# A change to a kernel

A Trainium2 kernel in raw Bass. Each change is traced through the code before it is run; then its result is given, and at the end why.

## The inputs

From the reference program:

~~~python
kernel_name = 'mk_seq_postln_d1_jaxref_r4_3dbb13'
~~~

The reference program's inputs, by name, type and shape:

~~~text
L0_attn_u: float32 [2, 2048, 256]
L0_attn_in_proj_w: float32 [256, 1288]
L0_attn_conv_weight: float32 [768, 1, 4]
L0_attn_conv_bias: float32 [768]
L0_attn_dt_bias: float32 [8]
L0_attn_A_log: float32 [8]
L0_attn_D_param: float32 [8]
L0_attn_norm_weight: float32 [512]
L0_attn_out_proj_w: float32 [512, 256]
L0_ffn_Wr: float32 [256, 8]
L0_ffn_W1: float32 [8, 256, 1024]
L0_ffn_b1: float32 [8, 1024]
L0_ffn_W2: float32 [8, 1024, 256]
L0_ffn_b2: float32 [8, 256]
~~~

## The kernel

This version passes the check below. Parts that the changes do not touch are left out, as marked.

~~~python
from contextlib import ExitStack
import numpy as np
import concourse.bass as bass
from concourse import mybir
ALU = mybir.AluOpType
ACT = mybir.ActivationFunctionType
AX = mybir.AxisListType.X
F32 = mybir.dt.float32
I32 = mybir.dt.int32
F32R = mybir.dt.float32r
HI_BITS = -(1 << 12)
P = 128
NB, L, D = 2, 2048, 256
DI, NS, NH, HD = 512, 128, 8, 64
TAPS = 4
NPROJ = 2 * DI + 2 * NS + NH
XT_TILES = (DI + 2 * NS) // P
XD_TILES = DI // P
NE, FF = 8, 1024
EPS = 1e-5
T = NB * L
NC = T // P
BLOCKS = T // P + NE - 1
LATE = 3
KD, KF, KI = D // P, FF // P, DI // P
M_ID, M_LE, M_GT, M_LT = range(4)
N_MASKS = 4
CW = N_MASKS * P + BLOCKS + NE + NC + P
ARENA = 50900
FILLS = 7
CONV = (TAPS - 1) * XT_TILES
SP_STEPS = 19
PARTS = [(0, NC // 2 - NB), (NC // 2 - NB, NC)]
ROUTE_ONEHOT = 8
def constants():
    k, m = np.arange(P)[:, None], np.arange(P)[None, :]
    masks = [k == m, k <= m, k > m, k < m]
    c, rest = np.zeros((P, CW), np.float32), N_MASKS * P
    for n, mask in enumerate(masks):
        c[:, n * P:(n + 1) * P] = mask
    c[:, rest:rest + BLOCKS] = np.arange(BLOCKS)
    c[:, rest + BLOCKS:rest + BLOCKS + NE] = NE - np.arange(NE)
    chunk = np.arange(NC)
    c[:, rest + BLOCKS + NE:CW - P] = (chunk % NB) * L + (chunk // NB) * P + k + 1
    c[:, CW - P:] = np.arange(P)
    return c
def wait(eng, sem, n):
    if not isinstance(n, int) or n > 0:
        eng.wait_ge(sem, n)
def settled(eng, turns):
    eng.sem_inc(turns, 1)
def edge(eng, sem, c, n):
    if isinstance(c, int):
        wait(eng, sem, n)
def on(c):
    return not isinstance(c, int) or 0 <= c < NC
def mamba_steps(eng, step, first):
    peeled, lag = 8, 6
    for t in range(first, peeled):
        step(t, t % 2)
    with eng.Fori(peeled // 2, NC // 2 - 1) as j:
        for par in range(2):
            step(2 * j + par, par)
    for t in range(NC - 2, NC + lag):
        step(t, t % 2)
def pre_steps(eng, pair_step, part_step):
    quads = NC // NB // 4
    for pair in range(4):
        pair_step(pair, pair, 0)
    for part in range(2):
        with eng.Fori(max(1, part * quads // 2), (part + 1) * quads // 2) as q:
            for r in range(4):
                pair_step(4 * q + r, r, part)
        part_step(part)
def block_steps(eng, step, first, last, before=None):
    for i in range(first, 8):
        step(i, i % 4, None)
    tail = (BLOCKS - 2) // 4 * 4
    with eng.Fori(2, tail // 4) as j:
        held = before(j) if before else None
        for r in range(4):
            step(4 * j + r, r, held)
    for i in range(tail, last):
        step(i, i % 4, None)
def build(nc, u, in_proj_w, conv_w, conv_b, dt_bias, a_log, d_param, norm_w, out_proj_w,
          wr, w1, b1, w2, b2, consts, out):
    x1_rows = nc.dram_tensor("x1_rows", [T + 1, D], F32, kind="Internal").ap()
    ctx = ExitStack()
    with ctx:
        wsize = KD * FF + KF * D
        wtotal = NE * wsize
        arena = ctx.enter_context(nc.sbuf_tensor("arena", [P, ARENA], F32))
        one_pass = ctx.enter_context(nc.sbuf_tensor("one_pass", [P, 2 * NH * P + P], F32R))
# ... lines 94 to 96 left out
        def carve(*shape):
            n = int(np.prod(shape))
            v = arena[:, at[0]:at[0] + n]
            at[0] += n
            if len(shape) == 2:
                v = v.rearrange("p (a b) -> p a b", a=shape[0])
            elif len(shape) == 3:
                v = v.rearrange("p (a b c) -> p a b c", a=shape[0], b=shape[1])
            return v
        w1_sb = arena[:, 0:NE * KD * FF].rearrange("p (e k f) -> p e k f", e=NE, k=KD)
        w2_sb = arena[:, NE * KD * FF:wtotal].rearrange("p (e k d) -> p e k d", e=NE, k=KF)
        at[0] = wtotal
        cst = carve(CW)
        masks = cst[:, 0:N_MASKS * P].rearrange("p (n m) -> p n m", n=N_MASKS)
        ident = masks[:, M_ID, :]
        iota_blk = cst[:, N_MASKS * P:N_MASKS * P + BLOCKS]
        prio = cst[:, N_MASKS * P + BLOCKS:N_MASKS * P + BLOCKS + NE]
        ids1 = cst[:, N_MASKS * P + BLOCKS + NE:CW - P]
        iota_slot = cst[:, CW - P:CW]
        ones = carve(P)
        half_neg = carve(2)
        logits = carve(NC, NE)
        wr_sb = carve(KD, NE)
        zrow = carve(D)
        persistent_end = at[0]
        b1_rep = carve(NE, FF)
        b2_rep = carve(NE, D)
        idx_f = carve(BLOCKS)
        idx_z = carve(BLOCKS)
        idx_i = carve(BLOCKS).bitcast(I32)
        prob_blk = carve(BLOCKS)
        eb_f = carve(BLOCKS)
        eb_i = carve(BLOCKS).bitcast(I32)
        idx_col = [carve(1).bitcast(I32) for _ in range(4)]
        idx_out = [carve(1).bitcast(I32) for _ in range(4)]
        temp_start = at[0]
        xg = [carve(D) for _ in range(4)]
        yo = [carve(D) for _ in range(4)]
        xgT = [carve(KD, P) for _ in range(2)]
        hp = [carve(FF) for _ in range(2)]
        hT = carve(KF, P)
        st2 = [carve(6) for _ in range(2)]
        mv2 = [carve(2) for _ in range(2)]
        rstd2 = [carve(2) for _ in range(2)]
        assert at[0] <= ARENA
        at[0] = temp_start
        lt = carve(NC, NE)
        ex = carve(NC, NE)
        onehot = carve(NC, NE)
        pref = [carve(NC, NE) for _ in range(2)]
        small = carve(16, NC)
        GT = 4
        oh_slot = [carve(GT, P) for _ in range(2)]
# ... lines 150 to 209 left out
        bank = [ctx.enter_context(nc.psum_tensor(f"bank{n}", [P, 512], F32)) for n in range(8)]
        def sem(name):
            return ctx.enter_context(nc.semaphore(name))
# ... lines 213 to 215 left out
        s_early = sem("early_experts_loaded")
        s_late = sem("late_experts_loaded")
        s_zrow = sem("zero_row_stored")
        s_fill = sem("fills_done")
# ... lines 220 to 233 left out
        s_ures = [sem(f"u_res_loaded{n}") for n in range(2)]
        s_x1st = [sem(f"x1_stored{n}") for n in range(2)]
        q_table = sem("table_touched")
        q_ut, q_ute = sem("u_and_x1_transposed"), sem("uT_and_x1T_ready")
# ... lines 238 to 242 left out
        q_ub, q_seg, q_exp, q_m = sem("a_mask_ready"), sem("segment_sums"), sem("decay_ready"), sem("m_ready")
        q_xdt, q_xdd, q_xd = sem("xdt_ready"), sem("xdd_ready"), sem("xD_ready")
        q_y, q_yv, q_sq = sem("y_products"), sem("y_steps"), sem("y_squared")
        q_st, q_sd, q_s = sem("state_product"), sem("state_decayed"), sem("state_updated")
        q_rms, q_yt, q_yte = sem("rms_steps"), sem("y_transposed"), sem("yT_ready")
        q_op, q_r, q_rstd, q_x1 = sem("out_product"), sem("residual_steps"), sem("rstd_steps"), sem("x1_ready")
        q_lg, q_lge = sem("logit_product"), sem("logits_ready")
        s_rv, s_rx, s_rp, s_ohs, s_inv = (sem("route_steps"), sem("route_exp"), sem("route_products"),
                                          sem("onehots_ready"), sem("slots_product"))
        s_route = sem("routing_done")
        g_idx, g_x = sem("gather_index_ready"), [sem(f"rows_gathered{n}") for n in range(4)]
        g_xt, g_xte = sem("xg_transposed"), sem("xgT_ready")
        g_w1, g_hb, g_h = sem("w1_product"), sem("h_biased"), sem("h_ready")
        g_ht, g_hte, g_w2 = sem("h_transposed"), sem("hT_ready"), sem("w2_product")
        g_r, g_rs, g_y = sem("block_residual_steps"), sem("block_rstd_steps"), sem("block_rows_ready")
        g_oidx, g_out = sem("scatter_index_ready"), [sem(f"rows_scattered{n}") for n in range(4)]
        def chunk_rows(c, par):
            return (c - par) * (P // 2) + par * L
        def heads(all_chunks, c, n=HD):
            return (all_chunks[:, bass.ds(c, 1), :].rearrange("p o h -> p (o h)").unsqueeze(2)
                    .broadcast_to([P, NH, n]))
        block = ctx.enter_context(nc.Block())
        @block.sync
        def _(sp):
            in_proj = in_proj_w.rearrange("(k p) n -> p k n", p=P)
            sp.dma_start(w_in[:, :, NPROJ - NH:], in_proj[:, :, NPROJ - NH:]).then_inc(s_param, 16)
            sp.dma_start(cst, consts).then_inc(s_const, 16)
            sp.dma_start(dtb_row, dt_bias.partition_broadcast(P)).then_inc(s_param, 16)
            sp.dma_start(negA, a_log.partition_broadcast(P)).then_inc(s_param, 16)
            def load_pair(pair, r, part):
                wait(sp, s_pre_t, pair - 3)
                sp.dma_start(pre_u[r], u[:, bass.ds(pair * P, P), :].rearrange("b p d -> p b d")).then_inc(s_pre_u[r], 16)
            pre_steps(sp, load_pair, lambda part: None)
            sp.dma_start(w_in[:, :, 0:NPROJ - NH], in_proj[:, :, 0:NPROJ - NH]).then_inc(s_param2, 16)
            sp.dma_start(w_out[:, :, :], out_proj_w.rearrange("(k p) n -> p k n", p=P)).then_inc(s_param2, 16)
            sp.dma_start(nw_col, norm_w).then_inc(s_param2, 16)
            sp.dma_start(cw_sb[:, :, :], conv_w).then_inc(s_param2, 16)
            sp.dma_start(cb_sb, conv_b).then_inc(s_param2, 16)
            sp.dma_start(d_row, d_param.partition_broadcast(P)).then_inc(s_param2, 16)
            sp.dma_start(wr_sb[:, :, :], wr.rearrange("(k p) e -> p k e", p=P)).then_inc(s_param2, 16)
            sp.wait_ge(s_fill, 1)
            sp.dma_start(x1_rows[T:T + 1, :], zrow[0:1, :]).then_inc(s_zrow, 16)
            def step(t, par):
                if on(t - 5):
                    wait(sp, q_x1, t - 4)
                    settled(sp, s_sp_turns)
                    sp.dma_start(x1_rows[bass.ds(chunk_rows(t - 5, 1 - par), P), :], u_res[1 - par]
                                 ).then_inc(s_x1st[1 - par], 16)
                if on(t + 2):
                    wait(sp, q_ut, t + 1)
                    c = t + 2
                    sp.dma_start(u_in[par], u[par, bass.ds((c - par) * (P // 2), P), :]).then_inc(s_uin[par], 16)
                c, p = t - 3, 1 - par
                if on(c):
                    if not isinstance(t, int) or t >= 5:
                        wait(sp, q_ut, t + 2)
                    wait(sp, s_x1st[p], 8 * (c - 2 - p) + 16)
                    settled(sp, s_sp_turns)
                    sp.dma_start(u_res[p], u[p, bass.ds((c - p) * (P // 2), P), :]).then_inc(s_ures[p], 16)
            mamba_steps(sp, step, -2)
            sp.wait_ge(q_lge, NC)
            sp.wait_ge(q_s, NC)
            sp.wait_ge(q_x1, NC)
            sp.wait_ge(q_sq, NC)
            for e in range(NE - LATE, NE):
                sp.dma_start(w1_sb[:, e, :, :], w1[e].rearrange("(k p) f -> p k f", p=P)).then_inc(s_late, 16)
                sp.dma_start(w2_sb[:, e, :, :], w2[e].rearrange("(k p) d -> p k d", p=P)).then_inc(s_late, 16)
            sp.dma_start(b1_rep[:, :, :].rearrange("p e f -> p (e f)"),
                         b1.rearrange("e f -> (e f)").partition_broadcast(P)).then_inc(s_late, 16)
            sp.dma_start(b2_rep[:, :, :].rearrange("p e f -> p (e f)"),
                         b2.rearrange("e f -> (e f)").partition_broadcast(P)).then_inc(s_late, 16)
        @block.gpsimd
        def _(pool):
            pool.memset(zrow, 0.0).then_inc(s_fill, 1)
            pool.memset(ones, 1.0).then_inc(s_fill, 1)
            pool.memset(half_neg, -0.5).then_inc(s_fill, 1)
            pool.memset(state[0][:, :, :], 0.0).then_inc(s_fill, 1)
            pool.memset(state[1][:, :, :], 0.0).then_inc(s_fill, 1)
            for par in range(2):
                pool.memset(xbc[par][:, :, 0:TAPS - 1], 0.0).then_inc(s_fill, 1)
            pool.wait_ge(s_fill, FILLS)
# ... lines 324 to 328 left out
            def step(t, par):
# ... lines 330 to 357 left out
                if on(c):
                    wait(pool, q_r, 3 * c + 3)
                    wait(pool, q_x1, c - 1)
                    settled(pool, s_pool_turns)
                    pool.tensor_scalar(rstd[:, p:p + 1], mv[p][:, 1:2], EPS, None, ALU.add).then_inc(q_rstd, 1)
                    wait(pool, q_rstd, 2 * c + 1)
                    pool.tensor_tensor(rstd[:, p:p + 1], rstd[:, p:p + 1], half_neg[:, 0:1], ALU.pow
# ... lines 365 to 368 left out
            for par in range(2):
                pool.wait_ge(s_x1st[par], 16 * NC // 2)
            limit_in, limit_out = T, T - 1
            def bstep(i, r, held):
                ok = lambda k: not isinstance(k, int) or 0 <= k < BLOCKS
                if ok(i + 2):
                    c, q = i + 2, (r + 2) % 4
                    wait(pool, g_y, c - 3)
                    pool.tensor_copy(idx_col[q], idx_i[:, bass.ds(c, 1)]).then_inc(g_idx, 1)
                    wait(pool, g_idx, c + 1)
                    settled(pool, s_pool_turns)
                    pool.indirect_dma_start(xg[q], None, x1_rows[:, :],
                                            bass.IndirectOffsetOnAxis(ap=idx_col[q], axis=0),
                                            bounds_check=limit_in, oob_is_err=False).then_inc(g_x[q], 16)
                if ok(i - 1):
                    c, q = i - 1, (r - 1) % 4
                    p = (r - 1) % 2
                    wait(pool, g_r, 4 * c + 4)
                    wait(pool, g_y, c - 1)
                    settled(pool, s_pool_turns)
                    pool.tensor_scalar(rstd2[p][:, 0:1], mv2[p][:, 1:2], EPS, None, ALU.add).then_inc(g_rs, 1)
                    wait(pool, g_rs, 2 * c + 1)
                    pool.tensor_tensor(rstd2[p][:, 1:2], rstd2[p][:, 0:1], half_neg[:, 0:1], ALU.pow
                                       ).then_inc(g_rs, 1)
                if ok(i - 2):
                    c, q = i - 2, (r - 2) % 4
                    wait(pool, g_out[q], 4 * (c - q))
                    pool.tensor_copy(idx_out[q], idx_i[:, bass.ds(c, 1)]).then_inc(g_oidx, 1)
                    wait(pool, g_oidx, c + 1)
                    wait(pool, g_y, c + 1)
                    settled(pool, s_pool_turns)
                    pool.indirect_dma_start(out, bass.IndirectOffsetOnAxis(ap=idx_out[q], axis=0), yo[q], None,
                                            bounds_check=limit_out, oob_is_err=False).then_inc(g_out[q], 16)
# ... lines 402 to 405 left out
        def _(pe):
            pe.wait_ge(s_const, 16)
            pe.wait_ge(s_param, 48)
            def transposes(pair, r):
                pe.wait_ge(s_pre_u[r], 4 * (pair - r) + 16)
                wait(pe, s_pre_ev, pair - 1)
                for b in range(NB):
                    for k in range(KD):
                        mm = pe.transpose(bank[r % 2][:, (b * KD + k) * P:(b * KD + k + 1) * P],
                                          pre_u[r][:, b, k * P:(k + 1) * P], ident)
                mm.then_inc(s_pre_t, 1)
            def products(pair, r, part):
                pe.wait_ge(s_pre_ev, pair + 1)
                for b in range(NB):
                    for k in range(KD):
                        mm = pe.matmul(bank[(2, 6)[part]][:, bass.ds(pair * (NB * NH) + b * NH, NH)],
                                       pre_uT[r % 2][:, b * KD + k, :], w_in[:, k, NPROJ - NH:NPROJ],
                                       start=(k == 0), stop=(k == KD - 1))
                mm.then_inc(s_pre_dt, 1)
            def pre_pair(pair, r, part):
                transposes(pair, r)
                if not isinstance(pair, int) or pair > 0:
                    products(pair - 1, (r - 1) % 4, part)
            def pre_part(part):
                if part == 1:
                    products(NC // NB - 1, 3, part)
            pre_steps(pe, pre_pair, pre_part)
            def turn(c, behind):
                return min(c + behind, NC) if isinstance(c, int) else c + behind
            def u_and_x1(t, par):
                if on(t + 1) or on(t - 5):
# ... lines 437 to 448 left out
                    mm.then_inc(q_ut, 1)
            def channels(t, par):
                c, p = t, par
                if on(c):
                    wait(pe, q_ute, c + 1)
                    wait(pe, q_tap, c)
                    for m in range(XT_TILES):
                        lo = DI + m * P
                        for k in range(KD):
                            mm = pe.matmul(bank[m // 3][:, (m % 3) * P:(m % 3 + 1) * P], w_in[:, k, lo:lo + P],
                                           uT[p][:, k, :], start=(k == 0), stop=(k == KD - 1))
                    mm.then_inc(q_inx, 1)
# ... lines 461 to 474 left out
            def step(t, par):
# ... lines 476 to 534 left out
                if on(c):
# ... lines 536 to 539 left out
                    for k in range(KI):
                        mm = pe.transpose(bank[2][:, k * P:(k + 1) * P], yf[:, k * P:(k + 1) * P], ident)
                    mm.then_inc(q_yt, 1)
                c, p = t - 2, par
# ... lines 544 to 554 left out
            pe.matmul(bank[1][:, 0:NC * NE], ones, flat(onehot), start=True, stop=True).then_inc(s_rp, 1)
            for g in range(NC // GT):
                pe.wait_ge(s_ohs, 3 + g + 1)
                for c in range(GT * g, GT * g + GT):
                    mm = pe.matmul(bank[2][:, 0:2 * BLOCKS], oh_slot[g % 2][:, c % GT, :], oh_blk[:, :, c, :],
                                   start=(c == 0), stop=(c == NC - 1))
                mm.then_inc(s_inv, 1)
            pe.wait_ge(s_route, 1)
            pe.wait_ge(s_early, 32 * (NE - LATE))
            pe.wait_ge(s_late, 32 * LATE + 32)
            def experts(j):
                return [pe.value_load(eb_i[0:1, bass.ds(4 * j + r, 1)], min_val=0, max_val=NE - 1)
                        for r in range(-1, 4)]
            def bstep(i, r, held):
                ok = lambda k: not isinstance(k, int) or 0 <= k < BLOCKS
                def expert(k, n):
                    if held is not None:
                        return held[n + 1]
                    return pe.value_load(eb_i[0:1, k:k + 1], min_val=0, max_val=NE - 1)
                if ok(i + 1):
                    c, q, p = i + 1, (r + 1) % 4, (r + 1) % 2
                    wait(pe, g_x[q], 4 * (c - q) + 16)
                    wait(pe, g_xte, c)
                    for k in range(KD):
                        mm = pe.transpose(bank[0][:, k * P:(k + 1) * P], xg[q][:, k * P:(k + 1) * P], ident)
                    mm.then_inc(g_xt, 1)
                if ok(i - 1):
                    c, p = i - 1, (r - 1) % 2
                    wait(pe, g_h, 2 * c + 2)
                    wait(pe, g_hte, 2 * c)
                    for k in range(KF):
                        mm = pe.transpose(bank[3 + k // 4][:, (k % 4) * P:(k % 4 + 1) * P],
                                          hp[p][:, k * P:(k + 1) * P], ident)
                    mm.then_inc(g_ht, 1)
                if ok(i):
                    c, p = i, r % 2
                    wait(pe, g_xte, c + 1)
                    wait(pe, g_hb, 2 * (c - 1))
                    e = expert(c, r)
                    for n in range(2):
                        for k in range(KD):
                            mm = pe.matmul(bank[(1, 6)[p] + n][:, :], xgT[p][:, k, :],
                                           w1_sb[:, bass.ds(e, 1), k, n * 512:(n + 1) * 512]
                                           .rearrange("p o f -> p (o f)"), start=(k == 0), stop=(k == KD - 1))
                        mm.then_inc(g_w1, 1)
                if ok(i - 1):
                    c, p = i - 1, (r - 1) % 2
                    wait(pe, g_hte, 2 * c + 2)
                    wait(pe, g_r, 4 * (c - 1) + 1)
                    e = expert(c, r - 1)
                    for k in range(KF):
                        mm = pe.matmul(bank[5][:, 0:D], hT[:, k, :], w2_sb[:, bass.ds(e, 1), k, :]
                                       .rearrange("p o d -> p (o d)"), start=(k == 0), stop=(k == KF - 1))
                    mm.then_inc(g_w2, 1)
            block_steps(pe, bstep, -1, BLOCKS + 1, experts)
        @block.scalar
        def _(act):
            act.wait_ge(s_param, 48)
            act.activation(negA, negA, ACT.Exp).then_inc(s_negA, 1)
            def pre_pair(pair, r, part):
                act.wait_ge(s_pre_t, pair + 1)
                wait(act, s_pre_dt, pair - 1)
                act.copy(pre_uT[r % 2].rearrange("p k t -> p (k t)"), bank[r % 2][:, :]).then_inc(s_pre_ev, 1)
            def pre_part(part):
                lo, hi = PARTS[part]
                act.wait_ge(s_sp, 1 + SP_STEPS * part + 2)
                act.activation(dta[:, lo:hi, :], dta[:, lo:hi, :], ACT.Exp, scale=-1.0).then_inc(s_spx, 1)
            pre_steps(act, pre_pair, pre_part)
            act.wait_ge(q_ut, 1)
            act.copy(uT[0].rearrange("p k t -> p (k t)"), bank[0][:, 0:D]).then_inc(q_ute, 1)
            act.wait_ge(s_sums, 1)
            flat = lambda v: v.rearrange("p c h -> p (c h)")
# ... lines 627 to 631 left out
            def step(t, par):
                if isinstance(t, int) and t < NE - LATE:
                    act.dma_start(w1_sb[:, t, :, :], w1[t].rearrange("(k p) f -> p k f", p=P)).then_inc(s_early, 16)
                    act.dma_start(w2_sb[:, t, :, :], w2[t].rearrange("(k p) d -> p k d", p=P)).then_inc(s_early, 16)
                if on(t):
                    wait(act, q_table, t)
# ... lines 638 to 659 left out
                if on(c):
                    wait(act, q_xt, c + 1)
                    wait(act, q_xdt, c - 1)
                    wait(act, q_xd, c - 1)
                    act.copy(x_sb[p].rearrange("p h d -> p (h d)"), bank[4][:, :]).then_inc(q_xte, 1)
                    wait(act, q_bc, c + 1)
                    wait(act, q_st, c - 1)
                    wait(act, q_cbm, c + 1)
                    act.copy(b_sb[p], bank[7][:, 0:P]).then_inc(q_be, 1)
                c, p = t - 1, 1 - par
                if on(c):
# ... lines 671 to 680 left out
                if on(t + 1) or on(t - 5):
                    wait(act, q_ut, t + 2)
                    if on(t - 5):
                        wait(act, q_lg, t - 5)
                        mm = act.copy(x1T.rearrange("p k t -> p (k t)"), bank[0][:, D:2 * D])
                    if on(t + 1):
                        mm = act.copy(uT[1 - par].rearrange("p k t -> p (k t)"), bank[0][:, 0:D])
                    mm.then_inc(q_ute, 1)
                c, p = t - 3, 1 - par
                if on(c):
                    wait(act, q_yt, c + 1)
                    wait(act, q_op, c)
                    act.copy(yT.rearrange("p k t -> p (k t)"), bank[2][:, :]).then_inc(q_yte, 1)
                c, p = t, par
                if on(c):
                    wait(act, q_conv, CONV * c + CONV)
                    wait(act, q_y, c - 1)
                    act.activation(xs[p], cv[p], ACT.Silu).then_inc(q_silx, 1)
            mamba_steps(act, step, 0)
            act.wait_ge(s_rv, 2)
            act.activation(ex, lt, ACT.Exp).then_inc(s_rx, 1)
            act.wait_ge(s_route, 1)
            def bstep(i, r, held):
                ok = lambda k: not isinstance(k, int) or 0 <= k < BLOCKS
                if ok(i + 1):
                    c, p = i + 1, (r + 1) % 2
                    wait(act, g_xt, c + 1)
                    wait(act, g_w1, 2 * (c - 1))
                    act.copy(xgT[p].rearrange("p k t -> p (k t)"), bank[0][:, 0:D]).then_inc(g_xte, 1)
                if ok(i - 1):
                    c, p = i - 1, (r - 1) % 2
                    wait(act, g_ht, c + 1)
                    wait(act, g_w2, c)
                    for n in range(2):
                        act.copy(hT[:, 4 * n:4 * n + 4, :].rearrange("p k t -> p (k t)"), bank[3 + n][:, :]).then_inc(g_hte, 1)
                if ok(i):
                    c, p = i, r % 2
                    for n in range(2):
                        wait(act, g_hb, 2 * c + n + 1)
                        act.activation(hp[p][:, n * 512:(n + 1) * 512], hp[p][:, n * 512:(n + 1) * 512],
                                       ACT.Gelu).then_inc(g_h, 1)
            block_steps(act, bstep, -1, BLOCKS + 1)
        @block.vector
        def _(dve):
            n = [0]
            def sp_step(ins):
                n[0] += 1
                ins.then_inc(s_sp, 1)
                dve.wait_ge(s_sp, n[0])
            dve.wait_ge(s_negA, 1)
            sp_step(dve.tensor_scalar(negA, negA, -1.0, None, ALU.mult))
            for part, (lo, hi) in enumerate(PARTS):
                psum_dt = bank[(2, 6)[part]][:, lo * NH:hi * NH].rearrange("p (c h) -> p c h", h=NH)
                x, e, d, q, s, dt, a = (v[:, lo:hi, :] for v in (dtx, dta, dts, dtq, dtp, dt_all, a_all))
                row = lambda v: v.unsqueeze(1).broadcast_to([P, hi - lo, NH])
                dve.wait_ge(s_pre_dt, hi // NB)
                sp_step(dve.tensor_tensor(x, psum_dt, row(dtb_row), ALU.add))
                sp_step(dve.scalar_tensor_tensor(out=e, in0=x, scalar=-1.0, in1=x, op0=ALU.mult, op1=ALU.max))
                dve.wait_ge(s_spx, part + 1)
                sp_step(dve.tensor_scalar(d, e, 2.0, None, ALU.add))
                sp_step(dve.reciprocal(d, d))
                sp_step(dve.tensor_tensor(d, d, e, ALU.mult))
                sp_step(dve.tensor_tensor(q, d, d, ALU.mult))
                sp_step(dve.tensor_scalar(s, q, 1.0 / 19, None, ALU.mult))
                for k in range(17, 1, -2):
                    sp_step(dve.scalar_tensor_tensor(out=s, in0=s, scalar=1.0 / k, in1=q, op0=ALU.add, op1=ALU.mult))
                sp_step(dve.scalar_tensor_tensor(out=s, in0=s, scalar=1.0, in1=d, op0=ALU.add, op1=ALU.mult))
                sp_step(dve.tensor_scalar(x, x, 0.0, None, ALU.max))
                sp_step(dve.scalar_tensor_tensor(out=dt, in0=s, scalar=2.0, in1=x, op0=ALU.mult, op1=ALU.add))
                sp_step(dve.tensor_tensor(a, dt, row(negA), ALU.mult))
            assert n[0] == 1 + 2 * SP_STEPS, n[0]
            dve.tensor_scalar(a_hi.bitcast(I32), a_all.bitcast(I32), HI_BITS, None, ALU.bitwise_and).then_inc(s_split, 1)
            dve.wait_ge(s_split, 1)
            dve.tensor_tensor(a_lo, a_all, a_hi, ALU.subtract).then_inc(s_split, 1)
            dve.tensor_copy(mask_gt, masks[:, M_GT, :]).then_inc(s_split, 1)
            dve.wait_ge(s_param2, 112)
            for k in range(KI):
                mm = dve.tensor_scalar(w_out[:, k, :], w_out[:, k, :], nw_col[:, k:k + 1], None, ALU.mult)
            mm.then_inc(s_wout, 1)
            dve.wait_ge(s_sumx, 2)
# ... lines 761 to 764 left out
            def step(t, par):
                def taps(c, p, k):
                    wait(dve, q_conv, CONV * c + XT_TILES * k) if k else wait(dve, q_tap, c + 1)
                    for m in range(XT_TILES):
                        dve.scalar_tensor_tensor(out=cv[p][:, m, :], in0=xbc[p][:, m, k:k + P],
                                                 scalar=cw_sb[:, m, k:k + 1], in1=cv[p][:, m, :], op0=ALU.mult,
                                                 op1=ALU.add).then_inc(q_conv, 1)
                if on(t):
                    taps(t, par, 0)
# ... lines 774 to 798 left out
                if on(r):
# ... lines 800 to 803 left out
                    dve.scalar_tensor_tensor(out=u_res[p], in0=bank[3][:, 0:D], scalar=rms[:, p:p + 1], in1=u_res[p],
                                             op0=ALU.mult, op1=ALU.add).then_inc(q_r, 1)
                if on(c):
                    wait(dve, q_yv, 4 * c + 1)
                    dve.tensor_tensor(y[p], bank[5][:, :].rearrange("p (h d) -> p h d", h=NH), y[p],
                                      ALU.add).then_inc(q_yv, 1)
                if on(r):
                    wait(dve, q_r, 3 * r + 1)
                    dve.bn_stats(bst[p], u_res[p]).then_inc(q_r, 1)
                if on(c):
                    wait(dve, q_yv, 4 * c + 2)
                    wait(dve, q_xd, c + 1)
                    dve.tensor_tensor(y[p], y[p], xD[p], ALU.add).then_inc(q_yv, 1)
                if on(r):
                    wait(dve, q_r, 3 * r + 2)
# ... lines 819 to 821 left out
                if on(c):
# ... lines 823 to 828 left out
                    dve.tensor_tensor(state[p], bank[4][:, :].rearrange("p (h d) -> p h d", h=NH), sdec[p],
                                      ALU.add).then_inc(q_s, 1)
                if on(t - 6):
                    wait(dve, q_lg, t - 5)
# ... lines 833 to 842 left out
            def rv(ins):
                r[0] += 1
                ins.then_inc(s_rv, 1)
                dve.wait_ge(s_rv, r[0])
# ... lines 847 to 864 left out
            while d < NC:
                rv(dve.tensor_copy(pref[1 - a][:, 0:d, :], pref[a][:, 0:d, :]))
                rv(dve.tensor_tensor(pref[1 - a][:, d:, :], pref[a][:, d:, :], pref[a][:, :NC - d, :], ALU.add))
                a, d = 1 - a, 2 * d
            blocks_i, blocks, end0, end1, start = (tiny[:, k, :] for k in range(5))
            rv(dve.tensor_scalar(blocks, pref[a][:, NC - 1, :], float(P - 1), None, ALU.add))
            rv(dve.tensor_copy(blocks_i.bitcast(I32), blocks))
            rv(dve.tensor_scalar(blocks_i.bitcast(I32), blocks_i.bitcast(I32), 7, None, ALU.logical_shift_right))
            rv(dve.tensor_copy(blocks, blocks_i.bitcast(I32)))
            rv(dve.tensor_copy(end0, blocks))
            ends, d = [end0, end1], 1
            while d < NE:
                rv(dve.tensor_copy(ends[1][:, 0:d], ends[0][:, 0:d]))
                rv(dve.tensor_tensor(ends[1][:, d:], ends[0][:, d:], ends[0][:, :NE - d], ALU.add))
                ends, d = ends[::-1], 2 * d
            end = ends[0]
            rv(dve.tensor_tensor(start, end, blocks, ALU.subtract))
            rv(dve.tensor_scalar(start, start, float(P), None, ALU.mult))
            rv(dve.tensor_tensor(lt, pref[a], ex, ALU.subtract))
            rv(dve.tensor_tensor(lt, lt, start.unsqueeze(1).broadcast_to([P, NC, NE]), ALU.add))
            rv(dve.tensor_tensor(lt.rearrange("p c e -> p (c e)"), bank[0][:, 0:NC * NE],
                                 lt.rearrange("p c e -> p (c e)"), ALU.add))
            rv(dve.tensor_tensor(lt, lt, onehot, ALU.mult))
            rv(dve.tensor_reduce(pos, lt, AX, ALU.add))
            rv(dve.tensor_copy(tmp_i, pos))
            rv(dve.tensor_scalar(slot_i, tmp_i, P - 1, None, ALU.bitwise_and))
            rv(dve.tensor_scalar(blk_i, tmp_i, 7, None, ALU.logical_shift_right))
            rv(dve.tensor_copy(slot, slot_i))
            rv(dve.tensor_copy(blk, blk_i))
            rv(dve.tensor_tensor(ge, iota_blk.unsqueeze(2).broadcast_to([P, BLOCKS, NE]),
                                 end.unsqueeze(1).broadcast_to([P, BLOCKS, NE]), ALU.is_ge))
            rv(dve.tensor_reduce(eb_f, ge, AX, ALU.add))
            rv(dve.tensor_scalar(eb_f, eb_f, float(NE - 1), None, ALU.min))
            rv(dve.tensor_copy(eb_i, eb_f))
            over_blk = lambda v: v.unsqueeze(2).broadcast_to([P, NC, BLOCKS])
            dve.tensor_tensor(oh_blk[:, 0, :, :], iota_blk.unsqueeze(1).broadcast_to([P, NC, BLOCKS]), over_blk(blk),
                              ALU.is_equal).then_inc(s_ohs, 1)
            dve.wait_ge(s_ohs, 1)
            dve.tensor_tensor(oh_blk[:, 1, :, :], oh_blk[:, 0, :, :], over_blk(prob), ALU.mult).then_inc(s_ohs, 1)
            dve.wait_ge(s_ohs, 2)
            dve.tensor_tensor(oh_blk[:, 0, :, :], oh_blk[:, 0, :, :], over_blk(ids1), ALU.mult).then_inc(s_ohs, 1)
            for g in range(NC // GT):
                wait(dve, s_inv, g - 1)
                dve.tensor_tensor(oh_slot[g % 2], iota_slot.unsqueeze(1).broadcast_to([P, GT, P]),
                                  slot[:, GT * g:GT * g + GT].unsqueeze(2).broadcast_to([P, GT, P]),
                                  ALU.is_equal).then_inc(s_ohs, 1)
            dve.wait_ge(s_inv, NC // GT)
            rv(dve.tensor_scalar(idx_z, bank[2][:, 0:BLOCKS], 0.0, float(T + 1), ALU.is_equal, ALU.mult))
            rv(dve.scalar_tensor_tensor(out=idx_f, in0=bank[2][:, 0:BLOCKS], scalar=-1.0, in1=idx_z,
                                        op0=ALU.add, op1=ALU.add))
            rv(dve.tensor_copy(prob_blk, bank[2][:, BLOCKS:2 * BLOCKS]))
            dve.tensor_copy(idx_i, idx_f).then_inc(s_route, 1)
            dve.wait_ge(s_route, 1)
            dve.wait_ge(s_late, 32 * LATE + 32)
            def experts(j):
                return [dve.value_load(eb_i[0:1, bass.ds(4 * j + r, 1)], min_val=0, max_val=NE - 1)
                        for r in range(-1, 4)]
            def bstep(i, r, held):
                ok = lambda k: not isinstance(k, int) or 0 <= k < BLOCKS
                def expert(k, n):
                    if held is not None:
                        return held[n + 1]
                    return dve.value_load(eb_i[0:1, k:k + 1], min_val=0, max_val=NE - 1)
                if ok(i):
                    c, p = i, r % 2
                    e = expert(c, r)
                    for n in range(2):
                        wait(dve, g_w1, 2 * c + n + 1)
                        wait(dve, g_ht, c - 1)
                        dve.tensor_tensor(hp[p][:, n * 512:(n + 1) * 512], bank[(1, 6)[p] + n][:, :],
                                          b1_rep[:, bass.ds(e, 1), n * 512:(n + 1) * 512].rearrange("p o f -> p (o f)"),
                                          ALU.add).then_inc(g_hb, 1)
                if ok(i - 1):
                    c, q, p = i - 1, (r - 1) % 4, (r - 1) % 2
                    wait(dve, g_w2, c + 1)
                    wait(dve, g_out[q], 4 * (c - q))
                    e = expert(c, r - 1)
                    dve.tensor_tensor(yo[q], bank[5][:, 0:D], b2_rep[:, bass.ds(e, 1), :].rearrange("p o d -> p (o d)"),
                                      ALU.add).then_inc(g_r, 1)
                    wait(dve, g_r, 4 * c + 1)
                    dve.scalar_tensor_tensor(out=yo[q], in0=yo[q], scalar=prob_blk[:, bass.ds(c, 1)], in1=xg[q],
                                             op0=ALU.mult, op1=ALU.add).then_inc(g_r, 1)
                    wait(dve, g_r, 4 * c + 2)
                    dve.bn_stats(st2[p], yo[q]).then_inc(g_r, 1)
                    wait(dve, g_r, 4 * c + 3)
                    wait(dve, g_rs, 2 * (c - 1))
                    settled(dve, s_dve_turns)
                    dve.bn_aggr(mv2[p], st2[p]).then_inc(g_r, 1)
                if ok(i - 1):
                    c, q, p = i - 1, (r - 1) % 4, (r - 1) % 2
                    wait(dve, g_rs, 2 * c + 2)
                    dve.tensor_scalar(yo[q], yo[q], mv2[p][:, 0:1], rstd2[p][:, 1:2], ALU.subtract,
                                      ALU.mult).then_inc(g_y, 1)
            block_steps(dve, bstep, 0, BLOCKS + 1, experts)
_INS = ["L0_attn_u", "L0_attn_in_proj_w", "L0_attn_conv_weight", "L0_attn_conv_bias", "L0_attn_dt_bias",
        "L0_attn_A_log", "L0_attn_D_param", "L0_attn_norm_weight", "L0_attn_out_proj_w",
        "L0_ffn_Wr", "L0_ffn_W1", "L0_ffn_b1", "L0_ffn_W2", "L0_ffn_b2"]
def kernel(**inputs):
    import concourse.bacc as bacc
    from concourse.bass_utils import run_bass_kernel_spmd as run
    nc = bacc.Bacc("TRN2", target_bir_lowering=False, num_devices=1)
    arrays, args = {}, []
    channels = lambda a: a.reshape(a.shape[0] // P, P, -1).swapaxes(0, 1)
    for name in _INS:
        a = np.asarray(inputs[name])
        if name.endswith("conv_weight"):
            a = channels(a)
        elif name.endswith(("conv_bias", "norm_weight")):
            a = channels(a)[:, :, 0]
        a = np.ascontiguousarray(a)
        arrays[f"in_{name}"] = a
        args.append(nc.dram_tensor(f"in_{name}", a.shape, mybir.dt.from_np(a.dtype), kind="ExternalInput").ap())
    arrays["in_constants"] = constants()
    args.append(nc.dram_tensor("in_constants", (P, CW), F32, kind="ExternalInput").ap())
    out = nc.dram_tensor("out", (T, D), F32, kind="ExternalOutput").ap()
    build(nc, *args, out)
    r = run(nc, [arrays], core_ids=[0])
    return r.results[0]["out"].reshape(NB, L, D)
~~~

## The check

Each version is built for the chip and then run in the instruction-level simulator with its race detector on. The run must end, and the outputs must be finite and agree with the reference within bounds. A version can fail by a data race, a semaphore race, a deadlock, NaN or inf, wrong values, a read of memory that it has not written, or a refusal by the build. The simulator fills memory that was never written with NaN and refuses most reads of bytes that still belong to an earlier tile.

## Change 1, to the kernel above

~~~diff
--- before.py
+++ after.py
@@ -119,7 +119,7 @@
         wr_sb = carve(KD, NE)
         zrow = carve(D)
         persistent_end = at[0]
-        b1_rep = carve(NE, FF)
+        b1_col = carve(NE, KF)
         b2_rep = carve(NE, D)
         idx_f = carve(BLOCKS)
         idx_z = carve(BLOCKS)
@@ -133,8 +133,9 @@
         xg = [carve(D) for _ in range(4)]
         yo = [carve(D) for _ in range(4)]
         xgT = [carve(KD, P) for _ in range(2)]
-        hp = [carve(FF) for _ in range(2)]
-        hT = carve(KF, P)
+        w1_cur = [carve(KD, FF) for _ in range(2)]
+        b1_cur = [carve(KF) for _ in range(2)]
+        hT = [carve(KF, P) for _ in range(2)]
         st2 = [carve(6) for _ in range(2)]
         mv2 = [carve(2) for _ in range(2)]
         rstd2 = [carve(2) for _ in range(2)]
@@ -252,8 +253,7 @@
         s_route = sem("routing_done")
         g_idx, g_x = sem("gather_index_ready"), [sem(f"rows_gathered{n}") for n in range(4)]
         g_xt, g_xte = sem("xg_transposed"), sem("xgT_ready")
-        g_w1, g_hb, g_h = sem("w1_product"), sem("h_biased"), sem("h_ready")
-        g_ht, g_hte, g_w2 = sem("h_transposed"), sem("hT_ready"), sem("w2_product")
+        g_cur, g_w1, g_h, g_w2 = sem("w1_and_b1_fetched"), sem("w1_product"), sem("hT_ready"), sem("w2_product")
         g_r, g_rs, g_y = sem("block_residual_steps"), sem("block_rstd_steps"), sem("block_rows_ready")
         g_oidx, g_out = sem("scatter_index_ready"), [sem(f"rows_scattered{n}") for n in range(4)]
         def chunk_rows(c, par):
@@ -304,11 +304,12 @@
             sp.wait_ge(q_s, NC)
             sp.wait_ge(q_x1, NC)
             sp.wait_ge(q_sq, NC)
+            for par in range(2):
+                sp.wait_ge(s_x1st[par], 16 * NC // 2)
             for e in range(NE - LATE, NE):
                 sp.dma_start(w1_sb[:, e, :, :], w1[e].rearrange("(k p) f -> p k f", p=P)).then_inc(s_late, 16)
                 sp.dma_start(w2_sb[:, e, :, :], w2[e].rearrange("(k p) d -> p k d", p=P)).then_inc(s_late, 16)
-            sp.dma_start(b1_rep[:, :, :].rearrange("p e f -> p (e f)"),
-                         b1.rearrange("e f -> (e f)").partition_broadcast(P)).then_inc(s_late, 16)
+            sp.dma_start(b1_col[:, :, :].rearrange("p e k -> p (e k)"), b1).then_inc(s_late, 16)
             sp.dma_start(b2_rep[:, :, :].rearrange("p e f -> p (e f)"),
                          b2.rearrange("e f -> (e f)").partition_broadcast(P)).then_inc(s_late, 16)
         @block.gpsimd
@@ -564,46 +565,35 @@
             pe.wait_ge(s_late, 32 * LATE + 32)
             def experts(j):
                 return [pe.value_load(eb_i[0:1, bass.ds(4 * j + r, 1)], min_val=0, max_val=NE - 1)
-                        for r in range(-1, 4)]
+                        for r in range(-1, 3)]
             def bstep(i, r, held):
                 ok = lambda k: not isinstance(k, int) or 0 <= k < BLOCKS
-                def expert(k, n):
-                    if held is not None:
-                        return held[n + 1]
-                    return pe.value_load(eb_i[0:1, k:k + 1], min_val=0, max_val=NE - 1)
                 if ok(i + 1):
-                    c, q, p = i + 1, (r + 1) % 4, (r + 1) % 2
+                    c, q = i + 1, (r + 1) % 4
                     wait(pe, g_x[q], 4 * (c - q) + 16)
                     wait(pe, g_xte, c)
                     for k in range(KD):
                         mm = pe.transpose(bank[0][:, k * P:(k + 1) * P], xg[q][:, k * P:(k + 1) * P], ident)
                     mm.then_inc(g_xt, 1)
+                if ok(i):
+                    c, p = i, r % 2
+                    wait(pe, g_cur, 2 * c + 2)
+                    wait(pe, g_xte, c + 1)
+                    wait(pe, g_h, 2 * (c - 1))
+                    for m in range(KF):
+                        for k in range(KD):
+                            mm = pe.matmul(bank[(1, 6)[p] + m // 4][:, (m % 4) * P:(m % 4 + 1) * P],
+                                           w1_cur[p][:, k, m * P:(m + 1) * P], xgT[p][:, k, :],
+                                           start=(k == 0), stop=(k == KD - 1))
+                        if m % 4 == 3:
+                            mm.then_inc(g_w1, 1)
                 if ok(i - 1):
                     c, p = i - 1, (r - 1) % 2
                     wait(pe, g_h, 2 * c + 2)
-                    wait(pe, g_hte, 2 * c)
+                    wait(pe, g_r, 4 * (c - 2) + 1)
+                    e = held[r] if held is not None else pe.value_load(eb_i[0:1, c:c + 1], min_val=0, max_val=NE - 1)
                     for k in range(KF):
-                        mm = pe.transpose(bank[3 + k // 4][:, (k % 4) * P:(k % 4 + 1) * P],
-                                          hp[p][:, k * P:(k + 1) * P], ident)
-                    mm.then_inc(g_ht, 1)
-                if ok(i):
-                    c, p = i, r % 2
-                    wait(pe, g_xte, c + 1)
-                    wait(pe, g_hb, 2 * (c - 1))
-                    e = expert(c, r)
-                    for n in range(2):
-                        for k in range(KD):
-                            mm = pe.matmul(bank[(1, 6)[p] + n][:, :], xgT[p][:, k, :],
-                                           w1_sb[:, bass.ds(e, 1), k, n * 512:(n + 1) * 512]
-                                           .rearrange("p o f -> p (o f)"), start=(k == 0), stop=(k == KD - 1))
-                        mm.then_inc(g_w1, 1)
-                if ok(i - 1):
-                    c, p = i - 1, (r - 1) % 2
-                    wait(pe, g_hte, 2 * c + 2)
-                    wait(pe, g_r, 4 * (c - 1) + 1)
-                    e = expert(c, r - 1)
-                    for k in range(KF):
-                        mm = pe.matmul(bank[5][:, 0:D], hT[:, k, :], w2_sb[:, bass.ds(e, 1), k, :]
+                        mm = pe.matmul(bank[3 + p][:, 0:D], hT[p][:, k, :], w2_sb[:, bass.ds(e, 1), k, :]
                                        .rearrange("p o d -> p (o d)"), start=(k == 0), stop=(k == KF - 1))
                     mm.then_inc(g_w2, 1)
             block_steps(pe, bstep, -1, BLOCKS + 1, experts)
@@ -707,18 +697,15 @@
                     wait(act, g_xt, c + 1)
                     wait(act, g_w1, 2 * (c - 1))
                     act.copy(xgT[p].rearrange("p k t -> p (k t)"), bank[0][:, 0:D]).then_inc(g_xte, 1)
-                if ok(i - 1):
-                    c, p = i - 1, (r - 1) % 2
-                    wait(act, g_ht, c + 1)
-                    wait(act, g_w2, c)
-                    for n in range(2):
-                        act.copy(hT[:, 4 * n:4 * n + 4, :].rearrange("p k t -> p (k t)"), bank[3 + n][:, :]).then_inc(g_hte, 1)
                 if ok(i):
                     c, p = i, r % 2
+                    wait(act, g_w2, c - 1)
                     for n in range(2):
-                        wait(act, g_hb, 2 * c + n + 1)
-                        act.activation(hp[p][:, n * 512:(n + 1) * 512], hp[p][:, n * 512:(n + 1) * 512],
-                                       ACT.Gelu).then_inc(g_h, 1)
+                        wait(act, g_w1, 2 * c + n + 1)
+                        for m in range(4 * n, 4 * n + 4):
+                            mm = act.activation(hT[p][:, m, :], bank[(1, 6)[p] + n][:, (m % 4) * P:(m % 4 + 1) * P],
+                                                ACT.Gelu, bias=b1_cur[p][:, m:m + 1])
+                        mm.then_inc(g_h, 1)
             block_steps(act, bstep, -1, BLOCKS + 1)
         @block.vector
         def _(dve):
@@ -896,6 +883,8 @@
             rv(dve.tensor_reduce(eb_f, ge, AX, ALU.add))
             rv(dve.tensor_scalar(eb_f, eb_f, float(NE - 1), None, ALU.min))
             rv(dve.tensor_copy(eb_i, eb_f))
+            for par in range(2):
+                dve.wait_ge(s_x1st[par], 16 * NC // 2)
             over_blk = lambda v: v.unsqueeze(2).broadcast_to([P, NC, BLOCKS])
             dve.tensor_tensor(oh_blk[:, 0, :, :], iota_blk.unsqueeze(1).broadcast_to([P, NC, BLOCKS]), over_blk(blk),
                               ALU.is_equal).then_inc(s_ohs, 1)
@@ -915,31 +904,32 @@
             rv(dve.tensor_copy(prob_blk, bank[2][:, BLOCKS:2 * BLOCKS]))
             dve.tensor_copy(idx_i, idx_f).then_inc(s_route, 1)
             dve.wait_ge(s_route, 1)
+            dve.wait_ge(s_early, 32 * (NE - LATE))
             dve.wait_ge(s_late, 32 * LATE + 32)
             def experts(j):
                 return [dve.value_load(eb_i[0:1, bass.ds(4 * j + r, 1)], min_val=0, max_val=NE - 1)
-                        for r in range(-1, 4)]
+                        for r in range(-1, 5)]
             def bstep(i, r, held):
                 ok = lambda k: not isinstance(k, int) or 0 <= k < BLOCKS
                 def expert(k, n):
                     if held is not None:
                         return held[n + 1]
                     return dve.value_load(eb_i[0:1, k:k + 1], min_val=0, max_val=NE - 1)
-                if ok(i):
-                    c, p = i, r % 2
-                    e = expert(c, r)
-                    for n in range(2):
-                        wait(dve, g_w1, 2 * c + n + 1)
-                        wait(dve, g_ht, c - 1)
-                        dve.tensor_tensor(hp[p][:, n * 512:(n + 1) * 512], bank[(1, 6)[p] + n][:, :],
-                                          b1_rep[:, bass.ds(e, 1), n * 512:(n + 1) * 512].rearrange("p o f -> p (o f)"),
-                                          ALU.add).then_inc(g_hb, 1)
+                if ok(i + 1):
+                    c, p = i + 1, (r + 1) % 2
+                    e = expert(c, r + 1)
+                    wait(dve, g_w1, 2 * (c - 1))
+                    dve.tensor_copy(w1_cur[p].rearrange("p k f -> p (k f)"), w1_sb[:, bass.ds(e, 1), :, :]
+                                    .rearrange("p o k f -> p (o k f)")).then_inc(g_cur, 1)
+                    wait(dve, g_h, 2 * (c - 1))
+                    dve.tensor_copy(b1_cur[p], b1_col[:, bass.ds(e, 1), :].rearrange("p o k -> p (o k)")
+                                    ).then_inc(g_cur, 1)
                 if ok(i - 1):
                     c, q, p = i - 1, (r - 1) % 4, (r - 1) % 2
                     wait(dve, g_w2, c + 1)
                     wait(dve, g_out[q], 4 * (c - q))
                     e = expert(c, r - 1)
-                    dve.tensor_tensor(yo[q], bank[5][:, 0:D], b2_rep[:, bass.ds(e, 1), :].rearrange("p o d -> p (o d)"),
+                    dve.tensor_tensor(yo[q], bank[3 + p][:, 0:D], b2_rep[:, bass.ds(e, 1), :].rearrange("p o d -> p (o d)"),
                                       ALU.add).then_inc(g_r, 1)
                     wait(dve, g_r, 4 * c + 1)
                     dve.scalar_tensor_tensor(out=yo[q], in0=yo[q], scalar=prob_blk[:, bass.ds(c, 1)], in1=xg[q],
@@ -955,7 +945,7 @@
                     wait(dve, g_rs, 2 * c + 2)
                     dve.tensor_scalar(yo[q], yo[q], mv2[p][:, 0:1], rstd2[p][:, 1:2], ALU.subtract,
                                       ALU.mult).then_inc(g_y, 1)
-            block_steps(dve, bstep, 0, BLOCKS + 1, experts)
+            block_steps(dve, bstep, -1, BLOCKS + 1, experts)
 _INS = ["L0_attn_u", "L0_attn_in_proj_w", "L0_attn_conv_weight", "L0_attn_conv_bias", "L0_attn_dt_bias",
         "L0_attn_A_log", "L0_attn_D_param", "L0_attn_norm_weight", "L0_attn_out_proj_w",
         "L0_ffn_Wr", "L0_ffn_W1", "L0_ffn_b1", "L0_ffn_W2", "L0_ffn_b2"]
@@ -971,6 +961,8 @@
             a = channels(a)
         elif name.endswith(("conv_bias", "norm_weight")):
             a = channels(a)[:, :, 0]
+        elif name.endswith("ffn_b1"):
+            a = channels(a.reshape(-1))[:, :, 0]
         a = np.ascontiguousarray(a)
         arrays[f"in_{name}"] = a
         args.append(nc.dram_tensor(f"in_{name}", a.shape, mybir.dt.from_np(a.dtype), kind="ExternalInput").ap())
~~~

### Trace

1. The diff in order.
   - Layout: `b1_rep` (8192 words) becomes `b1_col` (64). `hp` goes, `w1_cur`, `b1_cur` and a second `hT` come, and `temp_start` moves down.
   - Semaphores: `g_hb`, `g_ht`, `g_hte` go and `g_cur` comes.
   - SP: waits on `s_x1st`, then loads `b1_col`.
   - PE: W1 product transposed into banks 1,2 / 6,7; W2 into bank 3+p; four held experts.
   - ACT: Gelu from PSUM with bias into `hT[p]`.
   - DVE: `s_x1st` and `s_early` waits, six held experts, copies into `w1_cur` and `b1_cur`, first step -1.
   - Host: `b1` reshaped by `channels`.

2. Space. `wtotal` = 8·4096 = 32768. CW = 512+39+8+32+128 = 719. With 128+2+256+16+256, `persistent_end` = 34145. Then 64 + 2048 + 6·39 + 8 gives `temp_start` = 36499 (before: 44627). The block buffers add 1024+1024+512+4096+16+2048+12+4+4 = 8740, ending at 45239 < 50900. It fits.

3. Do routing buffers now land on live Mamba buffers? The carves of lines 150 to 209 are left out, so this rests on printed lines. The old `b1_rep` and `b2_rep` loads covered 34145 to 44385 after `q_lge`, `q_s`, `q_x1` and `q_sq` only. The old passing version therefore had no race between those loads and a `u_res` store reading that range. The printed routing buffers now begin at 36499: 768+512+512+1024 words to 39315, and `oh_blk` (2·32·39 = 2496) plus small ones should stay inside it. `eb_f` and `eb_i` (36413 to 36491) are inside too.

4. DVE routing does not print SP's four waits. Its beginning is left out. The last logits depend on x1, the out product, yT and the squares, so a routing start on ready logits follows those consumers. `q_s` is DVE's own increment. Only x1 stores lie outside that chain, and `dve.wait_ge(s_x1st[par], 16 * NC // 2)` covers what follows: 16 stores of 16 = 256 per parity, exactly the wait. SP issues the stores before its own tail waits, so no cycle arises.

5. Host bias: 8192 values → (64,128,1) → (128,64), giving `b1_col[p, 8e+k] = b1[e, 128k+p]`. The DMA has matching [128,64] sides. Its 16 plus `b2_rep`'s 16 keep `s_late` at 32·3+32 = 128.

6. Product orientation. The Trainium skill's TensorE page gives `lhsT.T @ rhs`. With `w1_cur` [d, f chunk] and `xgT` [d, token], the result is [f, token]. Partition f matches `bias=b1_cur[p][:, m:m + 1]`, a [128,1] pointer. Then `hT[p][:, k, :]` against w2 rows k·128+f gives [token, D]. Values match the old formula.

7. Do four accumulation groups in a bank destroy each other? The Trainium skill's PSUM page says `first_mm` clears a whole bank's bits, not data. Group m finishes both k before m+1 starts, so no open partial sum is lost. Output is 4·128 = 512 columns, one bank; W2 takes 256.

8. Expert indices. PE holds -1..2 and uses `held[r]` for block 4j+r-1: r=0 gives -1, r=3 gives 2. DVE holds -1..4; `expert(c, r + 1)` reads `held[r+2]`, at most 5, valid. The loop is j=2..8; the largest `eb_i` index is 36 < 39. At i=-1, r=3, block 0 uses p = 4%2 = 0. Trip i=7 copies block 8, i=8 copies 9, i=35 copies 36, i=37 copies 38, and i=38 none.

9. `w1_cur` handoff. DVE writes block c after `wait(dve, g_w1, 2 * (c - 1))`, meaning blocks up to c-2 are read. For c=2 it waits 2: block 0 finished. For c=20, 38. `b1_cur` waits `g_h` 2(c-1), which closes ACT's bias reads of c-2. PE waits `g_cur` 2c+2, both copies; ACT inherits this through `g_w1`. First writes at c=0 follow `s_route`, `s_early` 160 and `s_late` 128; `oh_slot` and `oh_blk` under them were closed by `s_inv` 8.

10. `xgT[p]`: ACT waits `g_w1` 2(c-1) before overwriting block c-2. `hT[p]`: ACT waits `g_w2` c-1, so W2 of c-2 has read it. PE reads after `g_h` 2c+2. Only every fourth Gelu increments; the skill's PSUM page calls ScalarE's queue strict FIFO. Is that enough for completion of the other three? The passing ACT code already publishes two copies (`x1T`, `uT`) by the last one's increment, and the check accepts it; the same holds for engine-attached completion here.

11. PSUM. Block c's W1 waits `g_h` 2(c-1): Gelu of c-2 has left the same pair. ACT reads the first bank after `g_w1` 2c+1, while PE writes the second; the next block uses the other pair. Bank 3+p waits `g_r` 4(c-2)+1, which is exactly the `yo` add of c-2. For c=2 this is 1; c=38 gives 145. DVE's read of bank 3 and PE's write of bank 4 are different banks. Bank 0 keeps its `g_xte` c wait. Banks 1 and 2 at first use follow DVE's routing reads through `s_route`.

12. Deadlock by hand.
    - Step -1: DVE copies block 0, PE transposes 0, ACT copies `xgT[0]`.
    - Step 0: PE transposes 1, needs `g_cur` 2 and runs W1(0); ACT copies `xgT[1]` and does Gelu(0); DVE copies block 1 without positive waits.
    - Step 1: PE transposes 2, runs W1(1) with `g_cur` 4, then W2(0) with `g_h` 2. DVE copies block 2 after `g_w1` 2 and `g_h` 2, then takes `g_w2` 1.
    - Step 20: DVE's copy of 21 needs W1(19) and Gelu(19), both from step 19. Its epilogue 19 needs W2(19), behind W1(20) needing `g_cur` 42, issued in DVE step 19.
    - Pool's gather of 22 needs `g_y` 19, block 18's finish in DVE step 19. No cycle.
    - Last: at i=39, W2(38) needs `g_h` 78 and DVE takes `g_w2` 39.

13. Removed waits. `g_hb`, `g_ht` and `g_hte` guarded `hp`, banks 1, 2, 6 and 7, banks 3/4 and the single `hT`; steps 10 and 11 name the replacements. No printed wait on them remains. Operands are legal: the DVE copy is SBUF to SBUF, fp32, with contiguous 2048 words, and ACT reads PSUM and writes SBUF.

14. Weighing. Every printed handoff closes. The riskiest new access is routing writes at 36499 upward over Mamba storage whose layout is left out; the old bias load over that range and the added `s_x1st` waits close what can be seen. The next risk is DVE's rewrite of `w1_cur[p]`, closed by `wait(dve, g_w1, 2 * (c - 1))`. A sixth held register on DVE is a small build risk. The forecast is a pass, with residual risk of a race in the unseen overlay.

Verdict before the run: it passes the check (chance of passing: 83 in 100).

### Result

The version passed the check.

## Why change 1 passed

A near version failed with a data race:

~~~text
RaceCondition: Single-core race (core 0)
READ(arena) without proper synchronization with prior op WRITE(arena) that updates early_experts_loaded to 16, but this READ only waited on early_experts_loaded >= 0. The prior op is SDMA packets on HWDGE queue of Activation (qActDynamicHW) engines 0,1,2,3,4,5,6,7,8,9,10,11,12,13,14,15 (#0 on engine 0).
Prior Instruction I-3932 : ACT DMACopy wait:S[fills_done]>=7 out=[dt.float32@arena_set:[[50900, 128], [1024, 2], [1, 1024]]] in=[dt.float32@in_L0_ffn_W1_set:[[1024, 128], [131072, 2], [1, 1024]]] queue=qActDynamicHW mode=Copy oob_is_err=True cce_op=AluOpType.bypass single_packet=False ant_dge_precooked=True  update:S[early_experts_loaded]+=16
[cut]
~~~

From that version to this one:

~~~diff
--- before.py
+++ after.py
@@ -905,4 +905,5 @@
             dve.tensor_copy(idx_i, idx_f).then_inc(s_route, 1)
             dve.wait_ge(s_route, 1)
+            dve.wait_ge(s_early, 32 * (NE - LATE))
             dve.wait_ge(s_late, 32 * LATE + 32)
             def experts(j):
~~~

The place that breaks most easily is the first DVE copy. `w1_sb` used to be read only by PE, behind `pe.wait_ge(s_early, 32 * (NE - LATE))`. DVE read only the biases, whose loads raise `s_late`. Now DVE itself reads `w1_sb` in its step -1, before PE's W1 product, so PE's wait cannot protect that read.

Experts 0 to 4 are loaded from the ACT queue, two DMAs of 16 each, so 5·32 = 160. `dve.wait_ge(s_early, 32 * (NE - LATE))` requires all 160. `s_late` at 128 covers experts 5 to 7 and the biases only.

The near version lacks exactly this line. Its message names the prior write: I-3932, from `in_L0_ffn_W1_set` into `arena`, raising `early_experts_loaded` to 16, with the reader having waited for >= 0. The message cuts off the reader. It is likely the DVE copy into `w1_cur`, since the added line alone removes the race.

The deciding rule comes from the Trainium skill's DMA page: a DMA's data has landed only at the full completion count. The message shows that no other wait of the reader supplies this order. That the near version would read stale weights on the chip is not run.

The trace in hindsight. The forecast was right. Step 9 decided it: "First writes at c=0 follow `s_route`, `s_early` 160 and `s_late` 128", and 160 = 5·32 matches the five early experts. Step 14 ranked the overlay and the `w1_cur` rewrite as the main risks and did not single out the `s_early` line. Steps 3 and 4 rest on left-out carves and the left-out start of routing; step 11 on the unprinted reader of bank 1; step 10 closes the unpublished Gelus by the passing code. The pass settles the overlay, register and Gelu-publication doubts for the build and the simulator, not for the chip.

To carry over. When a read of DMA-loaded weights moves to another engine, check that this engine waits for the full count of every semaphore that those loads raise, or inherits that wait through a later increment of an engine that has waited so, before its first read. A wait on the engine that used to read them does not cover it when the new read comes earlier.
